# A change to a kernel

A Trainium2 kernel in raw Bass. Each change is traced through the code before it is run; then its result is given, and at the end why.

## The inputs

The reference program's inputs, by name, type and shape:

~~~text
x: float32 [4, 512, 512]
ctx_2048: float32 [4, 1601, 512]
g_xattn: float32 [1]
g_ffn: float32 [1]
L0_ffn_w_gate: float32 [512, 2048]
L0_ffn_w_up: float32 [512, 2048]
L0_ffn_w_down: float32 [2048, 512]
~~~

## The kernel

This version passes the check below. Parts that the changes do not touch are left out, as marked.

~~~python
from contextlib import ExitStack
import concourse.bass as bass
from concourse import mybir
F32 = mybir.dt.float32
F32R = mybir.dt.float32r
BF16 = mybir.dt.bfloat16
F16 = mybir.dt.float16
U32 = mybir.dt.uint32
ALU = mybir.AluOpType
ACT = mybir.ActivationFunctionType
AX = mybir.AxisListType
P = 128
HEADS = 16
HD = 32
EPS = 1e-5
MASKED = -1e30
S_BANKS = 2
M_BANKS = 3
P_RING = 8
def gated_cross_attention_ffn(nc, x, ctx_kv, g_xattn, g_ffn, w_gate, w_up, w_down, out):
    B, SQ, D = x.shape
    SK = ctx_kv.shape[1]
    INNER = w_gate.shape[1]
    QT = SQ // P
    HG = P // HD
    G = D // P
    UNITS = B * G
    KT = -(-SK // P)
    KLAST = SK - (KT - 1) * P
    SHIFT = SK - SQ
    SKP = SK + SK % 2
    SCALE = float(HD) ** -0.5
    VW = HD + 1
# ... lines 34 to 37 left out
    MASKW = P + 2
# ... lines 39 to 52 left out
    CHUNKS = [(t, a, w) for t in range(QT) for a, w in max_chunks(t)]
    NCH = len(CHUNKS)
    PER_T = [len(max_chunks(t)) for t in range(QT)]
    EXPS = 2 * KT
    GROUPS = -(-KT // 4)
    TG = GROUPS + 1
# ... lines 59 to 63 left out
    with ExitStack() as outer:
        def sem(name):
            return outer.enter_context(nc.semaphore(name))
        def keep(name, shape, dt=F32):
            return outer.enter_context(nc.sbuf_tensor(name, shape, dt))
        x_sb = keep("x_sb", [P, UNITS, QT, P])
        ident = keep("ident", [P, P])
        gates = keep("gates", [P, 2])
        tanhs = keep("tanhs", [P, 2])
# ... lines 73 to 79 stand in the diff
        inv_scale = keep("inv_scale", [P, 3])
# ... lines 81 to 122 stand in the diff
            if kind < 2:
                w = (w_gate, w_up)[kind].rearrange("(c p) n -> p c n", p=P)
                src = w[:, 2 * half:2 * half + 2, SQ * j:SQ * j + SQ]
            else:
                src = w_down[SQ * j:SQ * j + SQ, :].rearrange("(p m) d -> p m d", m=M)[:, 2 * half:2 * half + 2, :]
            sp.dma_start(dst, src).then_inc(w_loaded[q % 3], 16)
        with ExitStack() as ctx:
            def sb(name, shape, dt=F32):
                return ctx.enter_context(nc.sbuf_tensor(name, shape, dt))
            def pb(name, shape, dt=F32):
                return ctx.enter_context(nc.psum_tensor(name, shape, dt))
            kv_sb = sb("kv_sb", [P, 2, KT, P])
            v_ones = sb("v_ones", [P, 2, KT, HG, VW + 1])
            kT_hi = sb("kT_hi", [P, SKP], F32R)
            kT_lo = sb("kT_lo", [P, SKP], F32R)
            qT_hi = sb("qT_hi", [P, SQ], F32R)
            qT_lo = sb("qT_lo", [P, SQ], F32R)
            k_stack = sb("k_stack", [3 * HD + 1, 4 * 2, SKP], F32R)
            q_stack = sb("q_stack", [3 * HD + 1, 4 * 2, SQ], F32R)
            xq = sb("xq", [P, 2, QT, P])
            probs = sb("probs", [P, P_RING, SQ])
            oT = sb("oT", [64 + VW, 2, SQ])
            ident_b = sb("ident_b", [P, P], BF16)
            mask_k = sb("mask_k", [P, MASKW], BF16)
            mask_q = sb("mask_q", [P, P], BF16)
            mean_u = sb("mean_u", [P, UNITS, QT])
            rstd_u = sb("rstd_u", [P, UNITS, QT])
            max_part = sb("max_part", [P, 2, 2, NCH])
# ... lines 151 to 157 stand in the diff
            ps_max = [pb(f"ps_max{i}", [P, 512]) for i in range(M_BANKS)]
            ps_s = [pb(f"ps_s{i}", [P, 512]) for i in range(S_BANKS)]
            ps_o = pb("ps_o", [P, 512])
            ps_t = pb("ps_t", [P, 512])
            ps_m = pb("ps_m", [P, 512])
            consts_zero = sem("consts_zero")
# ... lines 164 to 167 left out
            unit_stats = sem("unit_stats")
            xq_ready = sem("xq_ready")
            t_ready = sem("t_ready")
            hi_ready = sem("hi_ready")
            lo_ready = sem("lo_ready")
            stack_loaded = [sem(f"stack_loaded{i}") for i in range(4)]
            scan_loaded = sem("scan_loaded")
            scan_read = sem("scan_read")
            amax_ready = sem("amax_ready")
# ... lines 177 to 179 left out
            max_read = sem("max_read")
# ... lines 181 to 183 left out
            s_ready = sem("s_ready")
            exp_done = sem("exp_done")
            pv_done = sem("pv_done")
# ... lines 187 to 192 left out
            def all_periods(eng, period):
                period(0, 0, True, 2)
                with eng.Fori(0, LOOPS) as it:
                    for c in range(1, 4):
                        period(it, c, True, 2)
# ... lines 198 to 207 stand in the diff
                return n * p + last + 1 + M_BANKS
# ... lines 209 to 214 left out
            def _(sp):
# ... lines 216 to 218 left out
                def load_kv(b, g, par):
# ... lines 220 to 223 left out
                    sp.dma_start(kv_sb[0:KLAST, par, KT - 1, :], src[(KT - 1) * P:SK, :]
                                 ).then_inc(kv_loaded[par], 16)
                def load_x(b):
                    for g in range(G):
# ... lines 228 to 234 stand in the diff
                        sp.dma_start(w_raw[:, i, :], src[n]).then_inc(scan_loaded, 16)
                def fill_stacks(v, par, r):
# ... lines 237 to 261 left out
                def period(it, c, more, left):
                    par, r = c // 2, c % 2
# ... lines 264 to 270 stand in the diff
                        if c == 1:
                            load_kv((it + 1) // 2, 2 * ((it + 1) % 2) + 1, 1)
                        else:
# ... lines 274 to 280 stand in the diff
            @block.gpsimd
# ... lines 282 to 293 stand in the diff
                                       base=0, pattern=[[-1, P]], channel_multiplier=1)
                pool.affine_select(out=mask_k[:, :], in_=mask_k[:, :], compare_op=ALU.is_gt, fill=MASKED,
# ... lines 296 to 301 stand in the diff
                        pool.wait_ge(pv_done, 2 * EXPS * (v - 1) + P_RING)
                    pool.sem_inc(pool_passed, 1)
                    pool.tensor_copy(v_ones[:, par, 0:KT - 1, :, 0:HD],
                                     kv_sb[:, par, 0:KT - 1, :].rearrange("p t (h d) -> p t h d", h=HG)
                                     ).then_inc(v_ready, 1)
# ... lines 307 to 317 stand in the diff
                                          ).then_inc(amax_shared, 1)
            @block.scalar
# ... lines 320 to 335 stand in the diff
                                   ACT.Copy).then_inc(row_copied, 1)
                def copy_o(p, c):
                    act.wait_ge(pv_done, EXPS * (p + 1) + P_RING)
                    act.wait_ge(ot_ready, p + 1)
# ... lines 340 to 364 stand in the diff
                                copy_o(p - 1, (c + 3) % 4)
                        if more and kt in TURN_STEPS[c % 2]:
# ... lines 367 to 376 left out
            def _(dve):
# ... lines 378 to 406 stand in the diff
                    dve.wait_ge(max_scored, 2 * NCH * p + i + 1)
                    dve.tensor_reduce(max_part[:, c % 2, hh, n:n + 1], ps_max[i % M_BANKS][:, 0:CHUNKS[n][2]],
                                      AX.X, ALU.max).then_inc(max_read, 1)
# ... lines 410 to 418 left out
                def add_attention(p, c, u):
# ... lines 420 to 427 left out
                    last.then_inc(tail_chain, 1)
                    dve.wait_ge(tail_chain, 2 * p + 2)
# ... lines 430 to 455 stand in the diff
                    dve.wait_ge(scale_chain, 1)
# ... lines 457 to 462 left out
                    dve.reciprocal(w_scale[:, :], inv_scale[:, :]).then_inc(scale_chain, 1)
# ... lines 464 to 476 stand in the diff
                        for chunk in chunks_at(p, c, kt, left):
                            read_max(*chunk)
                        if kt == 2:
                            prev = 2 * it - 1 if c == 0 else 2 * it + (c - 1) // 2
                            if not (isinstance(p, int) and p == 0):
# ... lines 482 to 489 stand in the diff
            def _(pe):
                pe.sem_inc(pv_done, P_RING)
                pe.sem_inc(ot_ready, 2)
# ... lines 493 to 509 stand in the diff
                    t, a, w = CHUNKS[n]
                    bank = ps_max[i % M_BANKS]
                    pe.wait_ge(max_read, max_reads_before(p, i))
# ... lines 513 to 519 left out
                def max_row(p, c, hh):
                    pe.wait_ge(neg_ready, 2 * (p + 1))
                    for t in range(QT):
# ... lines 523 to 537 stand in the diff
                    K, q0, e = key_rows(kt), q_start(kt), 2 * kt + hh
                    pe.wait_ge(exp_done, EXPS * p + e + 1 + S_BANKS)
# ... lines 540 to 546 left out
                def turn_o(p, c):
# ... lines 548 to 551 left out
                    last.then_inc(ot_ready, 1)
                for i in range(TG):
                    turn(0, 1, 0, i)
# ... lines 555 to 565 stand in the diff
                    first = isinstance(p, int) and p == 0
                    if left == 2:
                        if first:
                            pe.wait_ge(stack_loaded[1], 16 * STACK_DMAS)
                        else:
                            pe.wait_ge(stack_loaded[(c + 2) % 4], 16 * STACK_DMAS * (it + 1 + c // 2))
                    for kt in range(KT):
                        chunks = chunks_at(p, c, kt, left)
# ... lines 574 to 585 stand in the diff
                            turn_o(p - 1, (c + 3) % 4)
# ... lines 587 to 608 left out
        with ExitStack() as ctx:
            def sb(name, shape, dt=F32):
                return ctx.enter_context(nc.sbuf_tensor(name, shape, dt))
# ... lines 612 to 618 left out
            xn = sb("xn", [P, QT, G, P])
            xT_hi = sb("xT_hi", [P, G, SQ], F16)
            xT_lo = sb("xT_lo", [P, G, SQ], F16)
# ... lines 622 to 636 left out
            factors = sem("factors")
            xn_ready = sem("xn_ready")
            xt_turned = sem("xt_turned")
            xt_hi_ready = sem("xt_hi_ready")
            xt_lo_ready = sem("xt_lo_ready")
# ... lines 642 to 644 left out
            silu_ready = sem("silu_ready")
            hid_ready = sem("hid_ready")
# ... lines 647 to 654 left out
            y_ready = sem("y_ready")
# ... lines 656 to 662 stand in the diff
                return kind, *(w[:, j, 2 * half:2 * half + 2, :] for w in (wd_hi, wd_lo))
            def raw(q):
# ... lines 665 to 675 stand in the diff
                    load_piece(sp, q)
# ... lines 677 to 686 left out
            def _(act):
                def split(q):
# ... lines 689 to 703 stand in the diff
                        s = i % 2
                        act.wait_ge(gate_ready, n + 1)
                        if not (first and i < 2):
# ... lines 707 to 715 stand in the diff
                        act.activation(mag[:, i % M, :], hid[:, s, :], ACT.Abs).then_inc(mag_ready, 1)
                        act.activation(hid_hi[:, i % M, :], hid[:, s, :], ACT.Copy).then_inc(hid_hi_ready, 1)
# ... lines 718 to 739 stand in the diff
                    dve.scalar_tensor_tensor(lo, raw(q), w_scale[:, kind:kind + 1], hi, ALU.mult, ALU.subtract
                                             ).then_inc(w_rest, 1)
                def select(k):
                    dve.wait_ge(mag_ready, M * (k + 1))
                    dve.tensor_tensor(beats[:, 0:3, :], mag[:, 0:3, :], mag[:, 1:4, :], ALU.is_ge)
                    dve.tensor_tensor(beats[:, 3:5, :], mag[:, 0:2, :], mag[:, 2:4, :], ALU.is_ge)
                    dve.tensor_tensor(beats[:, 5, :], mag[:, 0, :], mag[:, 3, :], ALU.is_ge
                                      ).then_inc(beats_ready, 1)
                    dve.wait_ge(beats_ready, k + 1)
                    dve.tensor_tensor(wins[:, 0:2, :], beats[:, 0:2, :], beats[:, 3:5, :], ALU.add)
                    dve.tensor_tensor(wins[:, 2, :], beats[:, 2, :], beats[:, 3, :], ALU.subtract)
                    dve.tensor_tensor(wins[:, 3, :], beats[:, 2, :], beats[:, 4, :], ALU.add
                                      ).then_inc(wins_ready, 1)
                    dve.wait_ge(wins_ready, 3 * k + 1)
                    dve.tensor_tensor(wins[:, 1:3, :], wins[:, 1:3, :], beats[:, 0:2, :], ALU.subtract)
                    dve.tensor_tensor(wins[:, 0, :], wins[:, 0, :], beats[:, 5, :], ALU.add)
                    dve.tensor_tensor(wins[:, 3, :], wins[:, 3, :], beats[:, 5, :], ALU.add
                                      ).then_inc(wins_ready, 1)
                    dve.wait_ge(wins_ready, 3 * k + 2)
                    for m, (least, op) in enumerate(((1.5, ALU.is_gt), (0.5, ALU.is_gt), (-0.5, ALU.is_gt),
                                                     (1.5, ALU.is_lt))):
                        last = dve.tensor_scalar(wins[:, m, :], wins[:, m, :], least, None, op)
                    last.then_inc(wins_ready, 1)
                    dve.wait_ge(wins_ready, 3 * k + 3)
                    dve.wait_ge(hid_lo_ready, M * (k + 1))
                    if not (isinstance(k, int) and k == 0):
                        dve.wait_ge(kept_used, k)
# ... lines 767 to 788 stand in the diff
                        s = i % 2
                        dve.wait_ge(tanh_done, n + 1)
                        dve.scalar_tensor_tensor(silu[:, s, :], silu[:, s, :], 1.0, ps_g[s][:, :],
                                                 ALU.add, ALU.mult).then_inc(silu_ready, 1)
                        dve.wait_ge(silu_ready, n + 1)
                        dve.wait_ge(up_ready, n + 1)
                        if not (first and i < 2):
# ... lines 796 to 816 stand in the diff
                                  0.5 / (X_SCALE * X_SCALE * HID_SCALE), ALU.mult, ALU.mult).then_inc(factors, 1)
# ... lines 818 to 835 stand in the diff
                                last = pe.matmul(ps_d[t][:, :], a[:, m, rows], w[:, j, m, :],
                                                 start=(j == 0 and m == 0 and n == 0),
                                                 stop=(j == JB - 1 and m == M - 1 and n == 2))
                        if j == JB - 1:
                            last.then_inc(down_ready, 1)
                        elif t == QT - 1:
# ... lines 842 to 881 stand in the diff
# ... lines 882 to 897 left out
~~~

## The check

Each version is built for the chip and then run in the instruction-level simulator with its race detector on. The run must end, and the outputs must be finite and agree with the reference within bounds. A version can fail by a data race, a semaphore race, a deadlock, NaN or inf, wrong values, a read of memory that it has not written, or a refusal by the build. The simulator fills memory that was never written with NaN and refuses most reads of bytes that still belong to an earlier tile. The race detector takes semaphore waits and drains, with what follows from them, as order. Queue order serves between TensorE's matmuls and transposes, except in the row-tile case below; on another engine it does not order a compute instruction's write after an earlier compute instruction's read, whatever the distance. It also counts as data races, when nothing orders them, two engines on one PSUM bank and 32-partition quadrant, reads included; two matmuls from different row tiles of one tiling mode into one bank and quadrant; and two Pool instructions in which different Q7 cores both read or both write the same 16 partitions, the cores being counted from each operand's start partition. A wait on an engine's compute instruction covers its earlier compute instructions. Most reads of SBUF or PSUM bytes last written under another tensor's name are refused, padding included.

## Change 1, to the kernel above

~~~diff
--- before.py
+++ after.py
@@ -73,7 +73,6 @@
         stats = keep("stats", [P, B * QT, 6])
         mv = keep("mv", [P, B * QT, 2])
         var = keep("var", [P, B * QT])
-        root = keep("root", [P, B * QT])
         rstd = keep("rstd", [P, B * QT])
         tmp_s = keep("tmp_s", [P, B * QT])
         w_raw = keep("w_raw", [P, 3, SCAN])
@@ -81,42 +80,46 @@
         w_scale = keep("w_scale", [P, 3])
         w_loaded = [sem(f"w_loaded{i}") for i in range(3)]
         ln_chain = sem("ln_chain")
-        root_ready = sem("root_ready")
+        rstd_ready = sem("rstd_ready")
         gates_loaded = sem("gates_loaded")
         tanh_ready = sem("tanh_ready")
         x_loaded = [sem("x_loaded_first"), sem("x_loaded_rest")]
         sp_passed = sem("sp_passed")
         pool_passed = sem("pool_passed")
-        def norm_stats(dve, turn, b0, b1):
-            done = [turn * 8]
-            n0, n1 = QT * b0, QT * b1
-            s = slice(n0, n1)
+        NORM_LINKS = 14
+        def norm_stats(dve, turn, b):
+            done = [NORM_LINKS * turn]
+            v, y, t = (w[:, :].rearrange("p (b t) -> p b t", b=B)[:, b] for w in (var, rstd, tmp_s))
+            mvb = mv[:, :, :].rearrange("p (b t) k -> p b t k", b=B)[:, b]
+            stb = stats[:, :, :].rearrange("p (b t) k -> p b t k", b=B)[:, b]
             def link(ins):
                 ins.then_inc(ln_chain, 1)
                 done[0] += 1
                 dve.wait_ge(ln_chain, done[0])
-            for n in range(n0, n1):
-                last = dve.bn_stats(stats[:, n, :], x_sb[:, G * (n // QT):G * (n // QT) + G, n % QT, :])
+            for n in range(QT):
+                xs = x_sb[:, :, n, :].rearrange("p (b g) d -> p b g d", b=B)[:, b]
+                last = dve.bn_stats(stb[:, n, :], xs)
             link(last)
-            for n in range(n0, n1):
-                last = dve.bn_aggr(mv[:, n, :], stats[:, n, :])
+            for n in range(QT):
+                last = dve.bn_aggr(mvb[:, n, :], stb[:, n, :])
             link(last)
-            link(dve.tensor_scalar(var[:, s], mv[:, s, 1], EPS, None, ALU.add))
-            dve.wait_ge(root_ready, turn + 1)
-            link(dve.reciprocal(rstd[:, s], root[:, s]))
-            link(dve.tensor_tensor(tmp_s[:, s], rstd[:, s], rstd[:, s], ALU.mult))
-            link(dve.scalar_tensor_tensor(tmp_s[:, s], tmp_s[:, s], -0.5, var[:, s], ALU.mult, ALU.mult))
-            link(dve.scalar_tensor_tensor(root[:, s], tmp_s[:, s], 1.5, rstd[:, s], ALU.add, ALU.mult))
-            link(dve.tensor_copy(rstd[:, s], root[:, s]))
-        def norm_root(act, turn, b0, b1):
-            act.wait_ge(ln_chain, 8 * turn + 3)
-            act.activation(root[:, QT * b0:QT * b1], var[:, QT * b0:QT * b1], ACT.Sqrt).then_inc(root_ready, 1)
+            link(dve.tensor_scalar(v, mvb[:, :, 1], EPS, None, ALU.add))
+            link(dve.reciprocal(t, v))
+            link(dve.tensor_scalar(t.bitcast(U32), t.bitcast(U32), 1, None, ALU.logical_shift_right))
+            link(dve.tensor_scalar(y, t, 0.97 * 2.0 ** 63.5, None, ALU.mult))
+            for step in range(3):
+                link(dve.tensor_tensor(t, y, y, ALU.mult))
+                link(dve.scalar_tensor_tensor(t, t, -0.5, v, ALU.mult, ALU.mult))
+                if step < 2:
+                    link(dve.scalar_tensor_tensor(y, t, 1.5, y, ALU.add, ALU.mult))
+            dve.scalar_tensor_tensor(y, t, 1.5, y, ALU.add, ALU.mult).then_inc(rstd_ready, 1)
         JB = INNER // SQ
         M = 4
         PIECES = 6 * JB
+        ORDER = [(0, 0), (0, 1), *((j - k // 2, k) for j in range(1, JB) for k in range(3)), (JB - 1, 2)]
         w_rest = sem("w_rest")
         def load_piece(sp, q):
-            j, kind, half = q // 6, q % 6 // 2, q % 2
+            j, kind, half = *ORDER[q // 2], q % 2
             if q >= 3:
                 sp.wait_ge(w_rest, q - 2)
             dst = w_raw[:, q % 3, :].rearrange("p (a n) -> p a n", a=2)
@@ -151,7 +154,7 @@
             neg_max = sb("neg_max", [P, 2, 2, QT], BF16)
             den_inv = sb("den_inv", [P, QT, 2])
             att = sb("att", [P, QT, 2, HD])
-            amax_part = sb("amax_part", [P, 3, 8])
+            amax_part = sb("amax_part", [P, 3, 8, 1])
             amax = sb("amax", [P, 3])
             amax_all = sb("amax_all", [P, 3])
             pow2 = sb("pow2", [P, 3])
@@ -198,10 +201,17 @@
                     period(it + 1, 0, True, 2)
                 for c in range(1, 4):
                     period(LOOPS, c, False, 3 - c)
+            CUTS = [0, 2, 4, 5, 8, 11, 14, 17, 19, 21, 23, 24, 25, 26]
             def chunks_at(p, c, kt, left):
                 if isinstance(p, int) and p == 0:
                     return [(1 + i // (2 * NCH), 1 + i // (2 * NCH), i % (2 * NCH)) for i in range(4 * kt, 4 * kt + 4)]
-                return [(p + 2, (c + 2) % 4, i) for i in (2 * kt, 2 * kt + 1)] if left == 2 else []
+                return [(p + 2, (c + 2) % 4, i) for i in range(CUTS[kt], CUTS[kt + 1])] if left == 2 else []
+            def score_bank(kt, hh, left):
+                return ps_s[hh] if left == 2 or kt % 2 == 0 else ps_max[hh]
+            START_BANKS = [ps_t, ps_m, ps_s[0], ps_s[1], ps_t]
+            START_CHUNKS = {14: 0, 17: 1, 20: 2, 22: 3, 24: 4}
+            def turn_bank(v, i):
+                return START_BANKS[i] if isinstance(v, int) and v < 2 else ps_t
             def max_reads_before(p, i):
                 n = 2 * NCH
                 last = i - M_BANKS if i >= M_BANKS else (n - 1 - (n - 1 - i) % M_BANKS) - n
@@ -228,7 +238,7 @@
                         sp.dma_start(x_sb[:, b * G + g, :, :], x_v[:, b, g]).then_inc(x_loaded[min(b, 1)], 16)
                 def scan_weights(n):
                     if not (isinstance(n, int) and n == 0):
-                        sp.wait_ge(scan_read, n)
+                        sp.wait_ge(scan_read, 3 * n)
                         sp.sem_inc(sp_passed, 1)
                     for i, w in enumerate((w_gate, w_up, w_down)):
                         src = w.rearrange("a n -> (a n)").rearrange("(p n k) -> n p k", p=P, k=SCAN)
@@ -264,7 +274,7 @@
                     u = 2 * it + par
                     if r == 0 and (more or c == 0):
                         fill_stacks(u + 1, 1 - par, 1)
-                    if c == 0:
+                    if c == 1:
                         scan_weights(it)
                     if r == 1 and more:
                         free_kv(u + 1)
@@ -274,7 +284,7 @@
                             load_kv(((it + 2) // 2) % B, 2 * ((it + 2) % 2), 0)
                         fill_stacks(u + 2, par, 0)
                 all_periods(sp, period)
-                sp.wait_ge(scan_read, 8)
+                sp.wait_ge(scan_read, 24)
                 for q in range(3):
                     load_piece(sp, q)
                 sp.wait_ge(kv_loaded[0], 32 * (UNITS // 2 + 1))
@@ -282,12 +292,10 @@
             def _(pool):
                 pool.memset(ident[:, :], 0.0)
                 pool.memset(ident_b[:, :], 0.0)
-                pool.memset(mask_k[:, :], 0.0)
-                pool.memset(mask_q[:, :], 0.0)
-                pool.memset(v_ones[:, :, :, :, :], 1.0)
                 pool.memset(kT_hi[:, SK:SKP].bitcast(F32), 0.0)
                 pool.memset(kT_lo[:, SK:SKP].bitcast(F32), 0.0)
-                pool.memset(oT[:, :, :], 0.0).then_inc(consts_zero, 1)
+                pool.memset(mask_k[:, :], 0.0)
+                pool.memset(mask_q[:, :], 0.0).then_inc(consts_zero, 1)
                 pool.wait_ge(consts_zero, 1)
                 for m in (ident, ident_b):
                     pool.affine_select(out=m[:, :], in_=m[:, :], compare_op=ALU.not_equal, fill=1.0,
@@ -296,6 +304,20 @@
                                    base=0, pattern=[[1, MASKW]], channel_multiplier=-1)
                 pool.affine_select(out=mask_q[:, :], in_=mask_q[:, :], compare_op=ALU.is_gt, fill=MASKED,
                                    base=0, pattern=[[-1, P]], channel_multiplier=1).then_inc(consts_ready, 1)
+                pool.memset(v_ones[:, :, :, :, :], 1.0)
+                pool.memset(oT[:, :, :], 0.0).then_inc(consts_zero, 1)
+                def norm_q(v, par, batch):
+                    pool.wait_ge(unit_stats, 2 * (batch + 1))
+                    pool.sem_inc(pool_passed, 1)
+                    if not (isinstance(v, int) and v < 2):
+                        pool.wait_ge(t_ready, TG * (v - 1))
+                        pool.sem_inc(pool_passed, 1)
+                    for t in range(QT):
+                        last = pool.tensor_scalar(xq[:, par, t, :], x_sb[:, v, t, :], mean_u[:, v, t:t + 1],
+                                                  rstd_u[:, v, t:t + 1], ALU.subtract, ALU.mult)
+                    last.then_inc(xq_ready, 1)
+                norm_q(0, 0, 0)
+                norm_q(1, 1, 0)
                 def copy_v(v, loads, par):
                     pool.wait_ge(kv_loaded[par], 32 * loads)
                     if not (isinstance(v, int) and v < 2):
@@ -307,11 +329,14 @@
                     pool.tensor_copy(v_ones[0:KLAST, par, KT - 1, :, 0:HD],
                                      kv_sb[0:KLAST, par, KT - 1, :].rearrange("p (h d) -> p h d", h=HG)
                                      ).then_inc(v_ready, 1)
+                pool.wait_ge(consts_zero, 2)
                 copy_v(0, 1, 0)
                 def period(it, c, more, left):
                     par = c // 2
                     if c == 0 or (c == 2 and more):
                         copy_v(2 * it + par + 1, it + 1 + par, 1 - par)
+                    if c % 2 == 1 and more:
+                        norm_q(2 * it + par + 2, par, (it + 1) // 2)
                 all_periods(pool, period)
                 pool.wait_ge(amax_ready, 1)
                 pool.partition_all_reduce(amax_all[:, :], amax[:, :], P, bass.bass_isa.ReduceOp.max
@@ -320,16 +345,15 @@
             def _(act):
                 act.sem_inc(exp_done, S_BANKS)
                 act.sem_inc(o_copied, 1)
-                norm_root(act, 0, 0, 1)
                 act.wait_ge(gates_loaded, 32)
                 act.activation(tanhs[:, :], gates[:, :], ACT.Tanh).then_inc(tanh_ready, 1)
                 def round_hi(v, i):
                     act.wait_ge(t_ready, TG * v + i + 1)
                     if i < GROUPS:
                         w = min(512, SK - 512 * i)
-                        act.activation(kT_hi[:, 512 * i:512 * i + w], ps_t[:, 0:w], ACT.Copy).then_inc(hi_ready, 1)
+                        act.activation(kT_hi[:, 512 * i:512 * i + w], turn_bank(v, i)[:, 0:w], ACT.Copy).then_inc(hi_ready, 1)
                     else:
-                        act.activation(qT_hi[:, :], ps_t[:, :], ACT.Copy).then_inc(hi_ready, 1)
+                        act.activation(qT_hi[:, :], turn_bank(v, i)[:, :], ACT.Copy).then_inc(hi_ready, 1)
                 def copy_row(p, c, hh):
                     act.wait_ge(row_ready, 2 * p + hh + 1)
                     act.activation(q_stack[3 * HD:3 * HD + 1, 2 * c + hh, :], ps_m[3 * HD:3 * HD + 1, :],
@@ -340,25 +364,22 @@
                     act.activation(oT[:, c % 2, :], ps_o[0:64 + VW, :], ACT.Copy).then_inc(o_copied, 1)
                 for i in range(TG):
                     round_hi(0, i)
-                for hh in range(2):
-                    copy_row(0, 0, hh)
                 for i in (0, 1):
                     act.wait_ge(stack_loaded[i], 16 * STACK_DMAS)
                 for i in range(TG):
                     round_hi(1, i)
-                norm_root(act, 1, 1, B)
+                for hh in range(2):
+                    copy_row(0, 0, hh)
                 def period(it, c, more, left):
                     p = 4 * it + c
                     u = 2 * it + c // 2
-                    if c == 2 and not more:
-                        norm_root(act, 2, 0, B - 1)
                     for kt in range(KT):
                         K, w = key_rows(kt), SQ - q_start(kt)
                         for hh in range(2):
                             e = 2 * kt + hh
                             act.wait_ge(s_ready, EXPS * p + e + 1)
                             act.wait_ge(pv_done, EXPS * p + e + 1)
-                            act.activation(probs[0:K, (EXPS * c + e) % P_RING, 0:w], ps_s[hh][0:K, 0:w],
+                            act.activation(probs[0:K, (EXPS * c + e) % P_RING, 0:w], score_bank(kt, hh, left)[0:K, 0:w],
                                            ACT.Exp, scale=SCALE).then_inc(exp_done, 1)
                         if kt == 0:
                             if not (isinstance(p, int) and p == 0):
@@ -378,29 +399,21 @@
                 dve.sem_inc(max_read, M_BANKS)
                 dve.memset(ps_o[:, :], 0.0)
                 dve.memset(k_stack[3 * HD:3 * HD + 1, :, :].bitcast(F32), 1.0).then_inc(ones_row, 1)
-                def unit_norms(turn, b0, b1):
+                def unit_norms(turn, b):
+                    dve.wait_ge(rstd_ready, turn + 1)
                     for dst, src in ((mean_u, mv[:, :, 0]), (rstd_u, rstd[:, :])):
                         dve.tensor_copy(
-                            dst[:, :, :].rearrange("p (b g) t -> p b g t", b=B)[:, b0:b1],
-                            src.rearrange("p (b t) -> p b t", b=B)[:, b0:b1].unsqueeze(2).to_broadcast(
-                                [P, b1 - b0, G, QT])).then_inc(unit_stats, 1)
-                    dve.wait_ge(unit_stats, 2 * (turn + 1))
-                dve.wait_ge(x_loaded[0], 16 * G)
-                norm_stats(dve, 0, 0, 1)
-                unit_norms(0, 0, 1)
-                def norm_q(u, par):
-                    for t in range(QT):
-                        last = dve.tensor_scalar(xq[:, par, t, :], x_sb[:, u, t, :], mean_u[:, u, t:t + 1],
-                                                 rstd_u[:, u, t:t + 1], ALU.subtract, ALU.mult)
-                    last.then_inc(xq_ready, 1)
+                            dst[:, :, :].rearrange("p (b g) t -> p b g t", b=B)[:, b],
+                            src.rearrange("p (b t) -> p b t", b=B)[:, b].unsqueeze(1).to_broadcast([P, G, QT])
+                            ).then_inc(unit_stats, 1)
                 def rest_lo(v, i):
                     dve.wait_ge(hi_ready, TG * v + i + 1)
                     if i < GROUPS:
                         s = slice(512 * i, min(SK, 512 * i + 512))
-                        dve.tensor_tensor(kT_lo[:, s], ps_t[:, 0:s.stop - s.start], kT_hi[:, s].bitcast(F32),
+                        dve.tensor_tensor(kT_lo[:, s], turn_bank(v, i)[:, 0:s.stop - s.start], kT_hi[:, s].bitcast(F32),
                                           ALU.subtract).then_inc(lo_ready, 1)
                     else:
-                        dve.tensor_tensor(qT_lo[:, :], ps_t[:, :], qT_hi[:, :].bitcast(F32),
+                        dve.tensor_tensor(qT_lo[:, :], turn_bank(v, i)[:, :], qT_hi[:, :].bitcast(F32),
                                           ALU.subtract).then_inc(lo_ready, 1)
                 def read_max(p, c, i):
                     hh, n = i // NCH, i % NCH
@@ -430,26 +443,25 @@
                     xs = x_sb[:, u, :, 64 * (c % 2):64 * (c % 2) + 64]
                     dve.tensor_tensor(xs, xs, att[:, :, :, :].rearrange("p t h d -> p t (h d)"),
                                       ALU.add).then_inc(x_added, 1)
-                norm_q(0, 0)
-                for i in range(TG):
+                for i in range(GROUPS):
                     rest_lo(0, i)
+                dve.wait_ge(x_loaded[0], 16 * G)
+                norm_stats(dve, 0, 0)
+                unit_norms(0, 0)
+                rest_lo(0, GROUPS)
                 for i in range(2 * NCH):
                     read_max(0, 0, i)
+                    if i in START_CHUNKS:
+                        rest_lo(1, START_CHUNKS[i])
                 join_max(0, 0)
-                norm_q(1, 1)
-                for i in range(TG):
-                    rest_lo(1, i)
-                dve.wait_ge(x_loaded[1], 16 * G * (B - 1))
-                norm_stats(dve, 1, 1, B)
-                unit_norms(1, 1, B)
                 dve.wait_ge(tanh_ready, 1)
-                def read_scan(n):
+                def read_scan(n, i):
                     dve.wait_ge(scan_loaded, 48 * (n + 1))
-                    dve.tensor_reduce(amax_part[:, :, n], w_raw[:, :, :], AX.X, ALU.max,
+                    dve.tensor_reduce(amax_part[:, i, n, :], w_raw[:, i, :], AX.X, ALU.max,
                                       apply_absolute_value=True).then_inc(scan_read, 1)
                 def join_scans():
-                    dve.wait_ge(scan_read, 8)
-                    dve.tensor_reduce(amax[:, :], amax_part[:, :, :], AX.X, ALU.max).then_inc(amax_ready, 1)
+                    dve.wait_ge(scan_read, 24)
+                    dve.tensor_reduce(amax[:, :], amax_part[:, :, :, 0], AX.X, ALU.max).then_inc(amax_ready, 1)
                 def weight_scales():
                     dve.wait_ge(amax_shared, 1)
                     dve.tensor_scalar(amax[:, :], amax_all[:, :], 1e-30, None, ALU.max).then_inc(scale_chain, 1)
@@ -464,13 +476,11 @@
                 def period(it, c, more, left):
                     p = 4 * it + c
                     u = 2 * it + c // 2
-                    if c % 2 == 1 and more:
-                        norm_q(u + 2, c // 2)
-                    if c == 1 and not more:
+                    if c == 2 and not more:
                         join_scans()
-                    if c == 2 and not more:
+                    if c == 3 and not more:
                         weight_scales()
-                        norm_stats(dve, 2, 0, B - 1)
+                        norm_stats(dve, LOOPS + 1, B - 2)
                     for kt in range(KT):
                         if left and kt == join_step(p):
                             join_max(p + 1, (c + 1) % 4)
@@ -482,8 +492,12 @@
                                 add_attention(p - 1, (c + 3) % 4, prev)
                         if more and kt in TURN_STEPS[c % 2]:
                             rest_lo(u + 2, TURN_STEPS[c % 2][kt])
-                        if c == 0 and kt == 8:
-                            read_scan(it)
+                        if c == 1 and kt in (6, 8, 10):
+                            read_scan(it, (6, 8, 10).index(kt))
+                        if c == 3 and more and kt == 8:
+                            dve.wait_ge(x_loaded[1], 16 * G * (B - 1))
+                            norm_stats(dve, it + 1, (it + 1) % B)
+                            unit_norms(it + 1, (it + 1) % B)
                 all_periods(dve, period)
                 add_attention(4 * LOOPS + 3, 3, 2 * LOOPS + 1)
             @block.tensor
@@ -493,17 +507,21 @@
                 pe.wait_ge(consts_ready, 1)
                 pe.wait_ge(ones_row, 1)
                 def turn(v, loads, par, i):
-                    pe.wait_ge(lo_ready, TG * v + i)
+                    bank = turn_bank(v, i)
+                    if not (isinstance(v, int) and v < 2):
+                        pe.wait_ge(lo_ready, TG * v + i)
+                    elif i == TG - 1 or v == 1:
+                        pe.wait_ge(lo_ready, TG * v + 1 if i == TG - 1 else TG)
                     if i < GROUPS:
                         pe.wait_ge(kv_loaded[par], 32 * loads)
                         for t in range(4 * i, min(KT, 4 * i + 4)):
                             K = key_rows(t)
-                            last = pe.transpose(ps_t[:, P * (t % 4):P * (t % 4) + K], kv_sb[0:K, par, t, :],
+                            last = pe.transpose(bank[:, P * (t % 4):P * (t % 4) + K], kv_sb[0:K, par, t, :],
                                                 ident[0:K, 0:K])
                     else:
                         pe.wait_ge(xq_ready, v + 1)
                         for t in range(QT):
-                            last = pe.transpose(ps_t[:, P * t:P * t + P], xq[:, par, t, :], ident[:, :])
+                            last = pe.transpose(bank[:, P * t:P * t + P], xq[:, par, t, :], ident[:, :])
                     last.then_inc(t_ready, 1)
                 def score_max(p, c, i):
                     hh, n = i // NCH, i % NCH
@@ -523,15 +541,22 @@
                         last = pe.matmul(ps_m[3 * HD:3 * HD + 1, P * t:P * t + P], neg_max[:, c % 2, hh, t:t + 1],
                                          ident_b[:, :], start=True, stop=True)
                     last.then_inc(row_ready, 1)
-                def score(p, c, kt, hh):
+                def score(p, c, kt, hh, left):
                     K, q0, slot = key_rows(kt), q_start(kt), 2 * c + hh
-                    pe.wait_ge(exp_done, EXPS * p + 2 * kt + hh + 1)
+                    bank = score_bank(kt, hh, left)
+                    e = 2 * kt + hh
+                    if left == 2 or (left == 1 and e < 4):
+                        pe.wait_ge(exp_done, EXPS * p + e + 1)
+                        if left == 1 and e == 2:
+                            pe.wait_ge(max_read, 8 * NCH * (LOOPS + 1) + M_BANKS)
+                    else:
+                        pe.wait_ge(exp_done, EXPS * p + e - 1)
                     d = diagonal(kt)
-                    last = pe.matmul(ps_s[hh][0:K, 0:SQ - q0], k_stack[:, slot, P * kt:P * kt + K],
+                    last = pe.matmul(bank[0:K, 0:SQ - q0], k_stack[:, slot, P * kt:P * kt + K],
                                      q_stack[:, slot, q0:SQ], start=True, stop=True)
                     if d:
                         m0, w = d
-                        last = pe.matmul(ps_s[hh][0:K, 0:w], ident_b[0:K, 0:K], mask_k[0:K, m0:m0 + w],
+                        last = pe.matmul(bank[0:K, 0:w], ident_b[0:K, 0:K], mask_k[0:K, m0:m0 + w],
                                          start=False, stop=True, skip_group_check=True)
                     last.then_inc(s_ready, 1)
                 def values(p, c, kt, hh, unit=None):
@@ -555,11 +580,12 @@
                 pe.wait_ge(stack_loaded[0], 16 * STACK_DMAS)
                 for i in range(2 * NCH):
                     score_max(0, 0, i)
+                    if i in START_CHUNKS:
+                        turn(1, 1, 1, START_CHUNKS[i])
+                pe.wait_ge(lo_ready, 2 * TG)
                 max_row(0, 0, 0)
                 pe.wait_ge(row_copied, 1)
                 max_row(0, 0, 1)
-                for i in range(TG):
-                    turn(1, 1, 1, i)
                 def period(it, c, more, left):
                     p = 4 * it + c
                     u = 2 * it + c // 2
@@ -574,12 +600,12 @@
                         half = len(chunks) // 2
                         if kt == 0:
                             pe.wait_ge(row_copied, 2 * (p + 1))
-                        score(p, c, kt, 0)
+                        score(p, c, kt, 0, left)
                         for chunk in chunks[:half]:
                             if first and chunk[0] == 2 and chunk[2] == 0:
                                 pe.wait_ge(stack_loaded[2], 16 * STACK_DMAS)
                             score_max(*chunk)
-                        score(p, c, kt, 1)
+                        score(p, c, kt, 1, left)
                         if more and kt in TURN_STEPS[c % 2]:
                             turn(u + 2, it + 2, c // 2, TURN_STEPS[c % 2][kt])
                         if kt == 2 and not first:
@@ -656,7 +682,7 @@
             y_stored = sem("y_stored")
             block = ctx.enter_context(nc.Block())
             def weights_of(q):
-                j, kind, half = q // 6, q % 6 // 2, q % 2
+                j, kind, half = *ORDER[q // 2], q % 2
                 if kind < 2:
                     hi, lo = ((wg_hi, wg_lo), (wu_hi, wu_lo))[kind]
                     return kind, *(w[:, 2 * half:2 * half + 2, SQ * j:SQ * j + SQ] for w in (hi, lo))
@@ -665,11 +691,16 @@
                 return w_raw[:, q % 3, :].rearrange("p (a n) -> p a n", a=2)
             def pieces_after(i):
                 j, m = i // M, i % M
-                return range(6 * (j + 1) + 2 * m, 6 * (j + 1) + 2 * m + 2) if m < 3 and j + 1 < JB else ()
+                q = 4 + 6 * j + 2 * (m - 1)
+                return range(q, q + 2) if m < 3 and 4 <= q < PIECES else ()
             def all_batches(eng, batch):
-                batch(0, True)
-                with eng.Fori(1, B) as b:
-                    batch(b, False)
+                batch(0)
+                with eng.Fori(1, B - 1) as b:
+                    batch(b)
+                batch(B - 1)
+            def is_batch(b, n):
+                return isinstance(b, int) and b == n
+            XT_BANKS = [ps_g[0], ps_u[0], ps_g[1], ps_u[1]]
             @block.sync
             def _(sp):
                 for q in range(3, PIECES):
@@ -689,15 +720,21 @@
                     kind, hi, _lo = weights_of(q)
                     act.wait_ge(w_loaded[q % 3], 16 * (q // 3 + 1))
                     act.activation(hi, raw(q), ACT.Copy, scale=w_scale[:, kind:kind + 1]).then_inc(w_round, 1)
-                def batch(b, first):
+                def turned_hi(b):
                     for c in range(G):
                         act.wait_ge(xt_turned, G * b + c + 1)
-                        if c == 0 and not first:
+                        if c == 0 and not is_batch(b, 0):
                             act.wait_ge(up_ready, IT * b)
-                        act.activation(xT_hi[:, c, :], ps_g[c % 2][:, :], ACT.Copy, scale=X_SCALE
+                        act.activation(xT_hi[:, c, :], XT_BANKS[c][:, :], ACT.Copy, scale=X_SCALE
                                        ).then_inc(xt_hi_ready, 1)
+                def batch(b):
+                    first = is_batch(b, 0)
                     if first:
-                        split(3)
+                        for q in (0, 1):
+                            split(q)
+                        turned_hi(0)
+                        for q in (2, 3):
+                            split(q)
                         act.wait_ge(factors, 2)
                     for i in range(IT):
                         n = IT * b + i
@@ -707,9 +744,6 @@
                             act.wait_ge(hid_ready, n - 1)
                         act.activation(silu[:, s, :], ps_g[s][:, :], ACT.Tanh, scale=tanh_scale[:, 0:1]
                                        ).then_inc(tanh_done, 1)
-                        if first and i == 0:
-                            for q in (4, 5):
-                                split(q)
                         act.wait_ge(hid_ready, n + 1)
                         if i % M == 0 and not (first and i == 0):
                             act.wait_ge(kept_ready, JB * b + i // M)
@@ -718,22 +752,25 @@
                         if first:
                             for q in pieces_after(i):
                                 split(q)
-                for q in range(3):
-                    split(q)
-                norm_root(act, 3, B - 1, B)
+                    if not is_batch(b, B - 1):
+                        turned_hi(b + 1)
                 all_batches(act, batch)
             @block.vector
             def _(dve):
-                def norm_tokens(b):
-                    if not isinstance(b, int):
+                def norm_tokens(b, tiles):
+                    if 0 in tiles and not is_batch(b, 0):
                         dve.wait_ge(xt_turned, G * b)
-                    for t in range(QT):
-                        last = dve.tensor_scalar(xn[:, t, :, :],
-                                                 x_sb[:, :, t, :].rearrange("p (b g) d -> p b g d", b=B)[:, b],
-                                                 mv[:, :, 0].rearrange("p (b t) -> p b t", b=B)[:, b, t:t + 1],
-                                                 rstd[:, :].rearrange("p (b t) -> p b t", b=B)[:, b, t:t + 1],
-                                                 ALU.subtract, ALU.mult)
-                    last.then_inc(xn_ready, 1)
+                    for t in tiles:
+                        dve.tensor_scalar(xn[:, t, :, :],
+                                          x_sb[:, :, t, :].rearrange("p (b g) d -> p b g d", b=B)[:, b],
+                                          mv[:, :, 0].rearrange("p (b t) -> p b t", b=B)[:, b, t:t + 1],
+                                          rstd[:, :].rearrange("p (b t) -> p b t", b=B)[:, b, t:t + 1],
+                                          ALU.subtract, ALU.mult).then_inc(xn_ready, 1)
+                def turned_lo(b):
+                    for c in range(G):
+                        dve.wait_ge(xt_hi_ready, G * b + c + 1)
+                        dve.scalar_tensor_tensor(xT_lo[:, c, :], XT_BANKS[c][:, :], X_SCALE, xT_hi[:, c, :],
+                                                 ALU.mult, ALU.subtract).then_inc(xt_lo_ready, 1)
                 def split(q):
                     kind, hi, lo = weights_of(q)
                     dve.wait_ge(w_round, q + 1)
@@ -767,22 +804,20 @@
                     dve.tensor_tensor(kept_hi[:, :, :], hid_hi[:, :, :], wins[:, :, :], ALU.mult)
                     dve.tensor_tensor(kept_lo[:, :, :], hid_lo[:, :, :], wins[:, :, :], ALU.mult
                                       ).then_inc(kept_ready, 1)
-                def add_down(b):
-                    for t in range(QT):
+                def add_down(b, tiles):
+                    for t in tiles:
                         dve.wait_ge(down_ready, QT * b + t + 1)
                         xv = x_sb[:, :, t, :].rearrange("p (b g) d -> p b g d", b=B)[:, b]
                         dve.scalar_tensor_tensor(xv, ps_d[t][:, :].rearrange("p (g d) -> p g d", g=G),
                                                  out_scale[:, 0:1], xv, ALU.mult, ALU.add).then_inc(y_ready, 1)
-                def batch(b, first):
-                    if not first:
-                        norm_tokens(b)
-                        select(JB * b - 1)
-                    for c in range(G):
-                        dve.wait_ge(xt_hi_ready, G * b + c + 1)
-                        dve.scalar_tensor_tensor(xT_lo[:, c, :], ps_g[c % 2][:, :], X_SCALE, xT_hi[:, c, :],
-                                                 ALU.mult, ALU.subtract).then_inc(xt_lo_ready, 1)
+                def batch(b):
+                    first = is_batch(b, 0)
                     if first:
-                        for q in range(4):
+                        norm_tokens(0, range(QT))
+                        for q in (0, 1):
+                            split(q)
+                        turned_lo(0)
+                        for q in (2, 3):
                             split(q)
                     for i in range(IT):
                         n = IT * b + i
@@ -796,21 +831,25 @@
                             dve.wait_ge(hid_lo_ready, n - 1)
                         dve.scalar_tensor_tensor(hid[:, s, :], silu[:, s, :], HID_SCALE, ps_u[s][:, :],
                                                  ALU.mult, ALU.mult).then_inc(hid_ready, 1)
-                        if first and i == 0:
-                            for q in (4, 5):
-                                split(q)
                         dve.wait_ge(hid_hi_ready, n + 1)
                         dve.tensor_tensor(hid_lo[:, i % M, :], hid[:, s, :], hid_hi[:, i % M, :],
                                           ALU.subtract).then_inc(hid_lo_ready, 1)
                         if first:
                             for q in pieces_after(i):
                                 split(q)
-                        if i % M == M - 1 and i < IT - 1:
+                        if first and i == STATS_TILE:
+                            norm_stats(dve, LOOPS + 2, B - 1)
+                        if not first and i in ADD_TILES:
+                            add_down(b - 1, ADD_TILES[i])
+                        if not is_batch(b, B - 1) and i in NORM_TILES:
+                            norm_tokens(b + 1, NORM_TILES[i])
+                        if i == IT - 1 and not is_batch(b, B - 1):
+                            turned_lo(b + 1)
+                        if i % M == M - 1:
                             select(JB * b + i // M)
-                        if i == M and not first:
-                            add_down(b - 1)
-                norm_tokens(0)
-                norm_stats(dve, 3, B - 1, B)
+                STATS_TILE = 10
+                ADD_TILES = {2: (0, 1), 4: (2,), 5: (3,)}
+                NORM_TILES = {12: (0, 1), 13: (2, 3)}
                 dve.tensor_scalar(tanh_scale[:, :], inv_scale[:, 0:1], 0.5 / X_SCALE, None, ALU.mult
                                   ).then_inc(factors, 1)
                 dve.tensor_scalar(out_scale[:, :], inv_scale[:, 0:1], inv_scale[:, 1:2],
@@ -818,18 +857,19 @@
                 dve.wait_ge(factors, 2)
                 dve.tensor_scalar(out_scale[:, :], out_scale[:, :], inv_scale[:, 2:3], tanhs[:, 1:2],
                                   ALU.mult, ALU.mult).then_inc(factors, 1)
+                dve.wait_ge(factors, 3)
                 all_batches(dve, batch)
-                select(JB * B - 1)
-                dve.wait_ge(factors, 3)
-                add_down(B - 1)
+                add_down(B - 1, range(QT))
             @block.tensor
             def _(pe):
-                def down(b, j):
+                def down(b, j, behind=None):
                     k = JB * b + j
                     pe.wait_ge(kept_ready, k + 1)
-                    if j == 0 and not (isinstance(b, int) and b == 0):
+                    if j == 0 and not is_batch(b, 0):
                         pe.wait_ge(y_ready, QT * b)
                     for t in range(QT):
+                        if t == 2 and behind:
+                            behind()
                         rows = slice(P * t, P * t + P)
                         for m in range(M):
                             for n, (a, w) in enumerate(((kept_hi, wd_hi), (kept_hi, wd_lo), (kept_lo, wd_hi))):
@@ -842,40 +882,45 @@
                             last.then_inc(kept_used, 1)
                     if j == JB - 1:
                         pe.sem_inc(kept_used, 1)
-                def batch(b, first):
-                    pe.wait_ge(xn_ready, b + 1)
+                def turn_x(b):
+                    pe.wait_ge(xn_ready, QT * (b + 1))
                     for c in range(G):
-                        if c < 2:
-                            if not first:
-                                pe.wait_ge(silu_ready, IT * b)
-                        else:
-                            pe.wait_ge(xt_lo_ready, G * b + c - 1)
+                        if not is_batch(b, 0):
+                            pe.wait_ge(hid_ready if c % 2 else silu_ready, IT * b - 1 + c // 2)
                         for t in range(QT):
-                            last = pe.transpose(ps_g[c % 2][:, P * t:P * t + P], xn[:, t, c, :], ident[:, :])
+                            last = pe.transpose(XT_BANKS[c][:, P * t:P * t + P], xn[:, t, c, :], ident[:, :])
                         last.then_inc(xt_turned, 1)
-                    if not first:
-                        down(b - 1, JB - 1)
+                def batch(b):
+                    first = is_batch(b, 0)
+                    if first:
+                        turn_x(0)
                     pe.wait_ge(xt_lo_ready, G * (b + 1))
                     for i in range(IT):
                         j, m = i // M, i % M
                         n = IT * b + i
                         s = i % 2
                         if first and m == 0:
-                            pe.wait_ge(w_rest, 6 * j + 4)
+                            pe.wait_ge(w_rest, 6 * j + 2 - (2 if j else 0))
                         for w_hi, w_lo, bank, read, ready in ((wg_hi, wg_lo, ps_g[s], silu_ready, gate_ready),
                                                               (wu_hi, wu_lo, ps_u[s], hid_ready, up_ready)):
                             if not (first and i < 2):
                                 pe.wait_ge(read, n - 1)
+                            if first and m == 0 and bank is ps_u[0]:
+                                pe.wait_ge(w_rest, 6 * j + 4 - (2 if j else 0))
                             cols = slice(SQ * j + m, SQ * j + SQ, M)
                             for c in range(G):
                                 for k, (w, xx) in enumerate(((w_hi, xT_hi), (w_hi, xT_lo), (w_lo, xT_hi))):
                                     last = pe.matmul(bank[:, :], w[:, c, cols], xx[:, c, :],
                                                      start=c == 0 and k == 0, stop=c == G - 1 and k == 2)
                             last.then_inc(ready, 1)
+                        if i == 1 and not first:
+                            pe.wait_ge(w_rest, PIECES)
+                            down(b - 1, JB - 1)
                         if m == M - 1 and j > 0:
                             if first:
-                                pe.wait_ge(w_rest, 6 * j)
-                            down(b, j - 1)
+                                pe.wait_ge(w_rest, 6 * j + 4)
+                            last_block = j == JB - 1 and not is_batch(b, B - 1)
+                            down(b, j - 1, (lambda: turn_x(b + 1)) if last_block else None)
                 all_batches(pe, batch)
                 down(B - 1, JB - 1)
 _INS = ["x", "ctx_2048", "g_xattn", "g_ffn", "L0_ffn_w_gate", "L0_ffn_w_up", "L0_ffn_w_down"]
~~~

### Trace

**1. Hunks in order.**
- `root`, `root_ready` and `norm_root` go. `norm_stats` becomes a DVE Newton rsqrt on `tmp_s`/`rstd`, with `NORM_LINKS = 14` and `rstd_ready`.
- `ORDER` reorders the weight pieces. `amax_part` gains an axis.
- `CUTS` re-cuts the max chunks. `score_bank` lends `ps_max[0..1]` to scores when `left < 2`. `START_BANKS`/`START_CHUNKS` spread the first two units' turns.
- SP: the scan moves to c 1, with counts of 3 per scan.
- Pool: constants split, `norm_q` moved here.
- ACT: start order changed; exp reads `score_bank`.
- DVE: per-batch stats in the loop, three scan reads, start order.
- PE: turn banks, `score` waits.
- FFN: piece order, `XT_BANKS`, `turn_x` behind `down`, placement of `add_down`, `norm_tokens`, `select`.

**2. Sizes.** The old chunk rule gave two per kt, so NCH = KT. `CUTS` must give 2·NCH = 26 at its last entry and has 14 entries, so KT = 13, EXPS = 26, GROUPS = 4, TG = 5. `scan_read` 8 in the old code gives LOOPS = 7, UNITS = 16. With G = B = 4 the five `START_BANKS` match TG.

**3. norm_stats.** Links: stats, aggr, add, reciprocal, shift, multiply make 6. Three steps add 3 + 3 + 2 = 8, so 14, equal to the constant. For v = 1, 1/v has bits 0x3f800000, halved to 0x1fc00000 = 1.5·2^-64, times 0.97·2^63.5 = 1.03: a good seed. The Trainium skill's scalar-operand page has logical shifts exact on raw bits. Each read of `t` follows a `ln_chain` wait. Memory and engine are legal for DVE.

**4. Turns.** In the loop, turn it+1 takes batch (it+1)%4: batches 1, 2, 3, 0, 1, 2, 3 for it = 0..6. Batch 0 at it = 3 follows units 0..3, finished in it 0, 1. Batch 1 at it = 4 follows its last add at (4, c 0). Batches 2 and 3 at it = 5, 6 are premature, but `norm_stats(dve, LOOPS + 1, B - 2)` and the FFN's `norm_stats(dve, LOOPS + 2, B - 1)` redo them. `unit_stats` thresholds 2·(batch+1) match the first four turns. At it = 6, `unit_norms` rewrites unit 15's mean while Pool's `norm_q(15)` belongs to the same period. `rest_lo(15, 4)` covers that read if its step is at kt 8 or before; `TURN_STEPS` is left out, so this stays open.

**5. Start.** PE `turn(0, 0..3)` writes ps_t, ps_m, ps_s[0], ps_s[1] with no lo wait; `turn(0, 4)` reuses ps_t after `lo_ready` 1. For v = 1, i 0..3 wait for 5, and i 4 for 6. Before `max_row(0, 0, 0)` uses ps_m, `pe.wait_ge(lo_ready, 2 * TG)` stands. DVE does rest_lo(0, 0..3), stats, then rest_lo(0, 4), which needs Pool's xq; Pool needs only `unit_stats`. No cycle. ACT's wait on both stack loads precedes round_hi(1), so kT_hi is not overwritten early.

**6. Pool constants.** `oT` and `v_ones` are now zeroed after `consts_ready`. `pool.wait_ge(consts_zero, 2)` precedes copy_v(0); PE's values depend on `v_ready`, and ACT's `copy_o` on `pv_done`. The oT write is therefore ordered.

**7. Score banks.** ACT seeds `exp_done` with 2. The wait `EXPS * p + e + 1` thus means exp e−2 has ended: right for two banks. The new `EXPS * p + e - 1` means exp e−4 has ended: right only where a bank recurs every four scores.

Final trips: `period(LOOPS, c, False, 3 - c)` gives left 2, 1, 0 for c 1, 2, 3.
- left 1: e 0..3 keep the strict wait, and e 2 also waits for `8 * NCH * (LOOPS + 1) + M_BANKS`, all 832 chunks plus the seed of 3. e 4 (kt 2, ps_s[0]) needs e 0: held.
- The last step kt 12 is even, so e 24 uses ps_s[0] and e 25 uses ps_s[1].
- left 0: kt 0 is even too, so e 0 uses ps_s[0] again, two scores later and not four.

Does the wait cover it? For e 0 with p = 31 it is `exp_done >= 806 - 1 = 805`, less the seed 803 exps, so indices 0..802. Period 30's e 24 has index 780 + 24 = 804. It is not covered. For e 1 the wait is 806, indices to 803, and e 25 is 805. Not covered either. For e 2 (ps_max[0], prior user e 22) the wait suffices.

**8. Could another wait cover step 7?** `row_copied` at kt 0 counts copy_row for p, made by ACT during period p−1 at a step whose line is left out. `join_max(p + 1)` works on chunks scored in period p−1, so it need not come late, and an early copy_row covers only earlier exps. `values` waits for exps, but its calls are left out. Printed signs point to a lag: its parameter `unit=None`, `turn_o(p - 1, ...)` after kt 2 of the next period, and ACT's `copy_o(p - 1, ...)` only after kt 0's exps. With a lag of one step, the last values before `score(31, 3, 0, 0, 0)` are those of kt 11, waiting only for e 23. ACT's read of e 24 and PE's write then share ps_s[0] with nothing between. The PSUM page says the hardware does not arbitrate such overlap.

**9. Scans.** Three increments per scan, SP waits for 3n, join waits for 24 = 8·3. SP loads at c 1 and DVE reads at c 1, kt 6, 8, 10. `weight_scales` at c 3 waits on Pool, whose last printed work is free by then. Closed.

**10. FFN.** `ORDER` has 2 + 3(JB−1) + 1 = 3·JB entries. Gate j ≥ 1 needs 6j pieces, up 6j+2, down(j−1) 6j+4: the three waits say so. `pieces_after` starts at q 4 and ends at 6·JB−1. `turn_x(b+1)` waits for silu/hid IT·(b+1)−1 + c//2, matching the last user of each bank. `turned_hi` waits `up_ready` before overwriting xT_hi. `add_down(b-1)` at tile 2 follows PE's down at tile 1, and down(b, 0) at tile 7 waits for `y_ready`.

**11. Weighing.** The start, norm and FFN rewrites hold on the printed lines. The bank rotation does not: thirteen steps are odd, so the pair of ps_s banks repeats across the left 1 to left 0 boundary under a four-deep wait. Only the left-out placement of `values` or copy_row could close it. The forecast is a data race on `ps_s[0]` between ACT's last exps of one period and PE's first scores of the next.

Verdict before the run: it fails with a data race (chance of passing: 29 in 100).

### Result

The version failed with a data race.

~~~text
PsumBankConflict: PSUM bank conflict (core 0): Activation READ(ps_s0) and the earlier PE WRITE(ps_s0) both use PSUM bank 3, partitions 0-31, and nothing orders them: the earlier instruction is PE instruction #3669 and engine Activation is only synchronized with PE instructions through #3664.
Prior Instruction I-4838 :  PE Matmult wait:S[exp_done]>=805 out=[dt.float32@ps_s0_set:[[512, 128], [1, 512]]] in=[dt.float32r@q_stack_set+3072:[[4096, 97], [1, 512]], dt.float32r@k_stack_set+9612:[[12816, 97], [1, 128]]] start_tensor_calc=True stop_tensor_calc=True tile_size=(128, 128) tile_position=(0, 0)  update:S[s_ready]++1
Current Instruction I-1522 : ACT Activation wait:S[pv_done]>=805 out=[dt.float32@probs_set+2048:[[4096, 65], [1, 66]]] in=[dt.float32@ps_s0_set:[[512, 65], [1, 66]], 0, 0.1767766952966369, 0] func=ActivationFunctionType.Exp  update:S[exp_done]++1
~~~

## Trying a fix

Step 7 found it. The PE wait `exp_done>=805` is score(31, 3, 0, 0, 0), where left is 0; the ACT wait `pv_done>=805` is exp e 24 of period 30, 780 + 24 + 1. Both use `ps_s[0]`. That score needs 807, and e 1 needs 808 against `ps_s[1]`.

~~~diff
--- before.py
+++ after.py
@@ -546,5 +546,5 @@
                     bank = score_bank(kt, hh, left)
                     e = 2 * kt + hh
-                    if left == 2 or (left == 1 and e < 4):
+                    if left == 2 or e < (4 if left == 1 else 2):
                         pe.wait_ge(exp_done, EXPS * p + e + 1)
                         if left == 1 and e == 2:
~~~

With left 0, e 0 and e 1 now wait for 807 and 808, so exps 804 and 805 have ended; e 2 and e 3 follow e 22 and e 23, already covered. No cycle arises: exp e 25 of period 30 needs values only up to e 17. The run had passed the loop, which eases the open point of unit 15. The last period and the FFN have not been shown to run, so a hidden fault there remains the risk. Chance of passing: 72 in 100.

The patched version passed the check.

The pass confirms that the stricter wait of e 0 closes the race on `ps_s[0]`, while that of e 1 guards `ps_s[1]`, and that nothing behind them fails the check; the patched version was not run on a chip. It cures the fault. It gives up the four-bank lead for e 0 and e 1 of period 31 only. The forecast's "No cycle arises" leans on `values` calls that are left out; the run ended, so none arose. The likely e 1 clash was never shown on its own.

## Why change 1 failed

A wait for bank reuse must cover that bank's last reader, across the period boundary too, unless another wait already orders the two. The check states the rule: two engines on one PSUM bank and 32-partition quadrant need an order, reads included. Before the change, each score waited for the exp two places earlier, which matched two banks at any KT, odd or even.

A chip can be harmed: the exp could read overwritten scores, or the two could collide, which the PSUM page says is not arbitrated.

The trace in hindsight. Step 7 decided it. Two slips touch no verdict: step 6 says `v_ones` is zeroed, but `pool.memset(v_ones[:, :, :, :, :], 1.0)` fills it with ones; step 4 has units 0..3 finished in it 0 and 1, but unit 3's last add comes at it 2, c 0.

Step 8 guessed, from left-out `values` and copy_row lines, that nothing else covered e 24; the failing run settles that doubt for this pair. The same arithmetic makes e 1 against e 25 likely, and the patched version orders both. Step 6 also leaned on the unprinted wait for `v_ready`.

Step 4's open doubt, `unit_norms` rewriting unit 15's mean beside Pool's `norm_q`, is eased by the pass: those lines are untouched in the patched version, and the detector found no race there. The `TURN_STEPS` entry that would show the order is not printed.

To carry over. When a change deepens a bank rotation and loosens its wait to match, list the last banks of one period beside the first of the next, because an odd step count can bring a bank back sooner than the wait assumes.
